# A change to a kernel

A Trainium2 kernel in Tile. Each change is traced through the code before it is run; then its result is given, and at the end why.

## The inputs

From the reference program:

~~~python
kernel_name = 'mk_gnn_ffn_d1_gnn_r8_b6500b'
def setup_inputs(seed: int=0):
    np.random.seed(seed)
    _w = jnp.asarray
    def _rec_inputs():
        import jax
        import jax.numpy as jnp
        _gk = jax.random.key(seed)
        x = -0.0002928 + 1 * jax.random.normal(jax.random.fold_in(_gk, 1), (2048, 256), jnp.float32)
        _s = jax.random.randint(jax.random.fold_in(_gk, 2), (32768,), 0, 2048, jnp.int32)
        _d = jax.random.randint(jax.random.fold_in(_gk, 3), (32768,), 0, 2048, jnp.int32)
        _loop = jnp.arange(2048, dtype=jnp.int32)
        src = jnp.concatenate([_s, _d, _loop])
        dst = jnp.concatenate([_d, _s, _loop])
        _o = jnp.argsort(dst, stable=True)
        src = src[_o]
        dst = dst[_o]
        edge_weight = 0.000469736 + 0.999927 * jax.random.normal(jax.random.fold_in(_gk, 12), (67584,), jnp.float32)
        node_vec1 = jax.random.uniform(jax.random.fold_in(_gk, 13), (2048, 1), jnp.float32, 0.0, 1)
        return (x, src, dst, edge_weight, node_vec1)
    x, src, dst, edge_weight, node_vec1 = _rec_inputs()
    def _L0_gnn_setup():
        import jax, jax.numpy as jnp
        import numpy as np
        IN_FEATURES = 2048
        OUT_FEATURES = 2048
        NNZ = 125000
        BATCH = 256
        key = jax.random.key(seed)
        k1, k2, k3 = jax.random.split(key, 3)
        x = jax.random.normal(k1, (IN_FEATURES, BATCH), dtype=jnp.float32)
        values = jax.random.normal(k2, (NNZ,), dtype=jnp.float32)
        indices = jax.random.randint(k3, (2, NNZ), 0, OUT_FEATURES, dtype=jnp.int64)
        bias = jnp.zeros((OUT_FEATURES, 1), dtype=jnp.float32)
        return {'x': x, 'values': values, 'indices': indices, 'bias': bias}
    _L0_gnn_all = _L0_gnn_setup()
    _L0_gnn_in = {k: v for k, v in _L0_gnn_all.items() if k in ()}
    del _L0_gnn_all
    def _L0_ffn_setup():
        import jax, jax.numpy as jnp
        import numpy as np
        TOP_K = 2
        LN_EPS = 1e-05
        key = jax.random.key(seed)
        ks = jax.random.split(key, 8)
        B, S, D, E, H = (16, 1024, 256, 8, 1024)
        x = jax.random.normal(ks[0], (B, S, D), dtype=jnp.float32)
        Wr = jax.random.normal(ks[1], (D, E), dtype=jnp.float32) * 0.1
        br = jnp.zeros((E,), dtype=jnp.float32)
        ln_g = jnp.ones((E, D), dtype=jnp.float32)
        ln_b = jnp.zeros((E, D), dtype=jnp.float32)
        W1 = jax.random.normal(ks[2], (E, D, H), dtype=jnp.float32) * (1.0 / np.sqrt(D))
        b1 = jnp.zeros((E, H), dtype=jnp.float32)
        W2 = jax.random.normal(ks[3], (E, H, D), dtype=jnp.float32) * (1.0 / np.sqrt(H))
        b2 = jnp.zeros((E, D), dtype=jnp.float32)
        return {'x': x, 'Wr': Wr, 'br': br, 'ln_g': ln_g, 'ln_b': ln_b, 'W1': W1, 'b1': b1, 'W2': W2, 'b2': b2}
    _L0_ffn_all = _L0_ffn_setup()
    _L0_ffn_in = {k: v for k, v in _L0_ffn_all.items() if k in ('Wr', 'br', 'ln_g', 'ln_b', 'W1', 'b1', 'W2', 'b2')}
    del _L0_ffn_all
    return {'x': x, 'src': src, 'dst': dst, 'edge_weight': edge_weight, 'node_vec1': node_vec1, 'L0_ffn_Wr': _L0_ffn_in['Wr'], 'L0_ffn_br': _L0_ffn_in['br'], 'L0_ffn_ln_g': _L0_ffn_in['ln_g'], 'L0_ffn_ln_b': _L0_ffn_in['ln_b'], 'L0_ffn_W1': _L0_ffn_in['W1'], 'L0_ffn_b1': _L0_ffn_in['b1'], 'L0_ffn_W2': _L0_ffn_in['W2'], 'L0_ffn_b2': _L0_ffn_in['b2']}
~~~

## The kernel

This version passes the check below. Parts that the changes do not touch are left out, as marked.

~~~python
from contextlib import ExitStack
from functools import partial
import concourse.bass as bass
import concourse.tile as tile
from concourse import mybir
from concourse._compat import with_exitstack
from concourse.bass import ds
from concourse.masks import make_identity
F32 = mybir.dt.float32
BF16 = mybir.dt.bfloat16
F16 = mybir.dt.float16
I32 = mybir.dt.int32
AF = mybir.ActivationFunctionType
OP = mybir.AluOpType
AX = mybir.AxisListType
PSUM = bass.MemoryType.PSUM
DRAM = bass.MemoryType.DRAM
WAITS = mybir.DependencyInfo(mybir.DependencyClass.Sync, mybir.DependencyReason.DATA)
P = 128
EPS = 1e-5
@with_exitstack
def kernel_body(
    ctx: ExitStack,
    tc: tile.TileContext,
    x: bass.AP,
    src: bass.AP,
    dst: bass.AP,
    edge_weight: bass.AP,
    node_vec1: bass.AP,
    Wr: bass.AP,
    br: bass.AP,
    ln_g: bass.AP,
    ln_b: bass.AP,
    W1: bass.AP,
    b1: bass.AP,
    W2: bass.AP,
    b2: bass.AP,
    out: bass.AP,
):
    nc = tc.nc
    N, D = x.shape
    NE, _, H = W1.shape
    E = src.shape[0]
    NB = N // P
    EJ = E // P
    KD = D // P
    KH = H // P
    GC = 2
    NG = N // GC
    GQ = NG // P
    RK = NB * GC
    GB = P // GC
# ... lines 53 to 58 stand in the diff
    NF = (2 * N // P + NE - 1) // TT
    NU = NF + NE
    DX = D + NE
    RW = D + 4
    AHEAD = 2
    EARLY = 3
    consts = ctx.enter_context(tc.tile_pool(name="consts", bufs=1))
    small = ctx.enter_context(tc.tile_pool(name="small", bufs=2))
# ... lines 67 to 107 stand in the diff
    nc.gpsimd.iota(tok1, pattern=[[P, NB], [0, 4]], base=1, channel_multiplier=1,
                   allow_small_or_imprecise_dtypes=True)
    spare_r = consts.tile([P, TT], F32, name="spare_r")
    nc.gpsimd.iota(spare_r, pattern=[[P, TT]], base=N, channel_multiplier=1,
                   allow_small_or_imprecise_dtypes=True)
    seen = consts.tile([P, NE], F32, name="seen")
    nc.gpsimd.iota(seen, pattern=[[NB, NE]], base=0, channel_multiplier=0,
                   allow_small_or_imprecise_dtypes=True)
    lists = consts.tile([P, P], F32, name="lists")
    slot_e = consts.tile([P, NU], F32, name="slot_e")
    tile_0 = consts.tile([P, TT, NU], F32, name="tile_0")
    slot_i = consts.tile([1, NU + 2], I32, name="slot_i")
    xr_d = dram.tile([N + TS, RW], F32, name="xr_d")
    y_d = dram.tile([N + TS, D], F32, name="y_d")
    cols_d = dram.tile([NE, P, KH + 2 * KD], F32, name="cols_d")
# ... lines 123 to 156 stand in the diff
        less = find.tile([P, GQ, P], F32, name="less")
        l = less[:, q0:q1, :]
        nc.vector.tensor_tensor(l, pf[:, None, :].to_broadcast([P, q1 - q0, P]),
                                col0[:, q0:q1, None].to_broadcast([P, q1 - q0, P]), OP.is_lt)
        nc.vector.tensor_reduce(blk[:, q0:q1], l, AX.X, OP.add)
        nc.vector.tensor_scalar(blk[:, q0:q1], blk[:, q0:q1], -1.0, 0.0, op0=OP.add, op1=OP.max)
        nc.vector.tensor_copy(blk_i[:, q0:q1], blk[:, q0:q1])
        nc.vector.tensor_scalar(mid[:, q0:q1], blk[:, q0:q1], float(EJ), EJ / 2, op0=OP.mult,
                                op1=OP.add)
    def get_run(q):
        runs[q] = find.tile([P, EJ], I32, name="run", bufs=3)
        nc.gpsimd.indirect_dma_start(
            out=runs[q],
            out_offset=None,
            in_=dst.rearrange("(p j) -> p j", p=P),
# ... lines 172 to 180 stand in the diff
        nc.vector.tensor_scalar(at_i[:, q:q + 1], a, float(E - P), None, op0=OP.min)
        wins[q] = []
        for name, t, dt in (("s", src, I32), ("d", dst, I32), ("w", edge_weight, F32)):
            w = find.tile([P, P], dt, name=f"win_{name}", bufs=3)
            nc.gpsimd.indirect_dma_start(
                out=w,
                out_offset=None,
                in_=one_d(t),
                in_offset=bass.IndirectOffsetOnAxis(ap=at_i[:, q:q + 1], axis=0),
            )
            wins[q].append(w)
    def block_stats(bn, mv, t, blocks):
        for b in blocks:
            nc.vector.bn_stats(bn[:, b, :], t[:, b, :D])
            nc.vector.bn_aggr(mv[:, b, :], bn[:, b, :])
    prep = pool("prep", 2)
    keys = pool("keys", 3)
    hotl = pool("hotl", 2)
    hotr = pool("hotr", 2)
    rowsp = pool("rowsp", 3)
    ps_k = pool("ps_k", 1, space=PSUM)
    ps_a = pool("ps_a", 3, space=PSUM)
    two = lambda t, g, n: t[:, g * GH:(g + 1) * GH, None, :].to_broadcast([P, GH, n // 2, 2])
# ... lines 204 to 256 stand in the diff
            ads[cb] = dram.tile([P, NB, P], F32, name="ad", bufs=CB)
        ad_v = ads[cb].rearrange("(m j) b r -> (j b) m r", m=GB // QP)
        ar = rowsp.tile([P, GH // QP, P], F32, name="ar")
        for m0 in range(0, GH // QP, 4):
            pa = ps_a.tile([P, 4, P], F32, name="pa")
            for m in range(4):
                for i in range(3):
                    for j in range(QP):
                        g = (m0 + m) * QP + j
                        nc.tensor.matmul(pa[j * RK:(j + 1) * RK, m, :], hr[:, g, i, :],
                                         hl[:, g, :], start=(i == 0), stop=(i == 2),
                                         tile_position=(0, j * RK))
            nc.scalar.copy(ar[:, m0:m0 + 4, :], pa)
        nc.sync.dma_start(ad_v[:, h * GH // QP:(h + 1) * GH // QP, :], ar)
        if h == 1:
            acs[cb] = (cols_0, cols_1)[cb // CB % 2].tile([P, NB, P], F32, name="ac")
            nc.sync.dma_start(acs[cb], ads[cb])
    def dense(g, b):
        pa = ps_s.tile([P, 2, 512], F32, name="py1")
        for i in range(2):
            for c in range(CB):
                nc.tensor.matmul(pa[:, i, :DX], acs[g * CB + c][:, b + i, :],
                                 xn_sb[:, g * CB + c, :], start=(c == 0), stop=(c == CB - 1))
        return b, pa
    def add(b, pa):
        nc.vector.tensor_add(acc[:, b:b + 2, :], acc[:, b:b + 2, :], pa[:, :, :DX])
    ads, acs = {}, {}
# ... lines 284 to 316 stand in the diff
            q = n // 4
# ... lines 318 to 335 stand in the diff
            make_cols(n, *hots.pop(n))
            g, k = divmod(n - 2 * CB - 1, 2 * CB)
            if g >= 0 and k < 2 * CB - 1:
# ... lines 339 to 347 stand in the diff
                nc.vector.reciprocal(rs, sd)
                shift = small.tile([P, NB], F32, name="shift", bufs=1)
                nc.vector.scalar_tensor_tensor(shift, mv[:, :, 0], -1.0, rs, op0=OP.mult,
                                               op1=OP.mult)
            if n == 1:
                tr = ps_k.tile([P, 3, P], F32, name="pk").rearrange("p a b -> p (a b)")
                nt = NE * KH + 2 * NE * KD + NB
                cols = consts.tile([P, nt], F32, name="cols")
                o = 0
                for rows in (b1_rows, g_rows, be_rows, nv_rows):
                    m = rows.shape[0]
                    nc.tensor.transpose(tr[:, o:o + m], rows, ident[:m, :m])
                    o += m
                for k in range(KD):
                    nc.tensor.matmul(tr[:, nt:nt + NE], ones, wr_sb[:, k, :], start=(k == 0),
                                     stop=(k == KD - 1))
                nc.scalar.copy(cols, tr[:, :nt])
                nv_c = cols[:, NE * (KH + 2 * KD):]
                by_e = consts.tile([P, NE, KH + 2 * KD], F32, name="by_e")
                o = 0
                for lo, m in ((0, KH), (KH, KD), (KH + KD, KD)):
                    nc.vector.tensor_copy(by_e[:, :, lo:lo + m],
                                          cols[:, o:o + NE * m].rearrange("p (e n) -> p e n", n=m))
                    o += NE * m
                nc.sync.dma_start(cols_d.rearrange("e p c -> p e c"), by_e)
                wc = consts.tile([P, KD, NE], F32, name="wc")
# ... lines 374 to 385 stand in the diff
                        nc.tensor.matmul(pl[:, 0, b * NE:(b + 1) * NE], xT[:, 2 * b + k, :],
# ... lines 387 to 394 stand in the diff
                    for k in range(KD):
                        nc.tensor.transpose(pt[:, 2 * b + k, :],
                                            xn_sb[:, b0 + b, k * P:(k + 1) * P], ident)
                xT = rowsp.tile([P, GH // QP, P], F32, name="ar")
                nc.scalar.copy(xT, pt)
            if 6 <= n < 10:
# ... lines 401 to 407 stand in the diff
                nc.vector.tensor_tensor(acc[:, :, D:], xn_sb[:, :, D:],
                                        sd[:, :, None].to_broadcast([P, NB, NE]), OP.mult)
                nc.sync.dma_start(xr_d[N:, :].rearrange("(t p) c -> p t c", p=P),
                                  none[:, None, :].to_broadcast([P, TT, RW]))
                nc.sync.dma_start(y_d[N:, :].rearrange("(t p) d -> p t d", p=P),
                                  none[:, None, :D].to_broadcast([P, TT, D]))
            if n == NH - 3:
                used = small.tile([P, 1], F32, name="used", bufs=1)
                nc.vector.tensor_reduce(used, used_q, AX.X, OP.add)
                used_i = small.tile([1, 1], I32, name="used_i", bufs=1)
                pu = ps_k.tile([P, 3, P], F32, name="pk")[:, 0, :1]
                nc.tensor.matmul(pu, ones, used, start=True, stop=True)
                nc.vector.tensor_copy(used_i, pu[0:1, :])
        for p in late:
            add(*p)
        late = []
    edges.close()
    _, (n_used,) = nc.values_load_multi_w_load_instructions(
        used_i, min_val=0, max_val=E,
        skip_runtime_bounds_check_because="a count of edges",
    )
    xn_d = dram.tile([N, DX], F32, name="xn_d")
    last_g = NB // CB - 1
    with tc.If(n_used < E):
        nc.sync.dma_start(xn_d.rearrange("(b p) d -> p b d", p=P), xn_sb)
        nc.sync.dma_start(acc[:, :, :D], xv)
        for b in range(NB):
            nc.vector.tensor_scalar(acc[:, b, :D], acc[:, b, :D], nv_c[:, b:b + 1], None,
                                    op0=OP.add)
        nc.vector.tensor_tensor(acc[:, :, D:], xn_sb[:, :, D:],
                                sd[:, :, None].to_broadcast([P, NB, NE]), OP.mult)
        for c in range(CB):
            nc.vector.memset(acs[last_g * CB + c], 0.0)
        by_tile = lambda t: t.rearrange("(t p o) -> t p o", p=P, o=1)
        with tc.tile_pool(name="any", bufs=2) as anyp, tc.tile_pool(
            name="ps_any", bufs=2, space=PSUM
        ) as ps_any:
            off = anyp.tile([P, NB], F32, name="off", bufs=1)
            nc.gpsimd.iota(off, pattern=[[-P, NB]], base=0, channel_multiplier=0,
                           allow_small_or_imprecise_dtypes=True)
            with tc.For_i(0, E // P, 1) as t:
                cells = []
                for name, a, dt in (("s_t", src, I32), ("d_t", dst, I32),
# ... lines 451 to 456 left out
                nc.gpsimd.indirect_dma_start(
# ... lines 458 to 460 left out
                    in_offset=bass.IndirectOffsetOnAxis(ap=d_t, axis=0),
# ... lines 462 to 464 left out
                s_b = anyp.tile([P, NB], F32, name="s_b")
                nc.vector.tensor_scalar(s_b, off, s_f, None, op0=OP.add)
                for b in range(NB):
                    hot = anyp.tile([P, P], F32, name="hot")
                    nc.vector.tensor_scalar(hot, iota_p, s_b[:, b:b + 1], w_t, op0=OP.is_equal,
                                            op1=OP.mult)
                    ps = ps_any.tile([P, DX], F32, name="ps")
                    nc.tensor.matmul(ps, hot, g, start=True, stop=True)
                    nc.vector.tensor_add(acc[:, b, :], acc[:, b, :], ps)
    right = lambda name, bufs, **k: ctx.enter_context(
        tc.tile_pool(name=name, bufs=bufs, side="right", reuse_waits="tile", **k))
    NA = 10
    wpool = right("wpool", 1)
    slotp = right("slot", 2)
    ps_x = ctx.enter_context(tc.tile_pool(name="ps_x", bufs=1, side="right", space=PSUM))
    ps_r = ctx.enter_context(tc.tile_pool(name="ps_r", bufs=1, side="right", space=PSUM))
    route_s = ctx.enter_context(ExitStack())
    route = route_s.enter_context(
        tc.tile_pool(name="route", bufs=2, side="right", reuse_waits="tile"))
    def new_set(pool, i, n=TT):
        return (
            pool.tile([P, n, RW], F32, name=f"xs{i}"),
            pool.tile([P, KD, H], F32, name=f"w1_{i}"),
            pool.tile([P, KH, D], F32, name=f"w2_{i}"),
            pool.tile([P, KH + 2 * KD], F32, name=f"ec{i}"),
            pool.tile([P, D], F32, name=f"b2_{i}"),
        )
    def new_head(pool, i, n=TT):
        return (
            pool.tile([P, KD, n * P], F32, name=f"xeT{i}"),
            pool.tile([P, n], F32, name=f"wt{i}"),
            pool.tile([P, n, D], F32, name=f"b2w{i}"),
        )
    class Slot:
# ... lines 499 to 505 stand in the diff
    for i in range(EARLY + NF):
        k = i - EARLY if i - EARLY < LAST else i - EARLY + 2
        if k < NF:
# ... lines 509 to 515 stand in the diff
        counts = ps_r.tile([P, 4, 16, NE], F32, name="counts")
        lists_0 = route.tile([P, P], F32, name="lists_0", bufs=1)
        squares = route.tile([P, NB], F32, name="squares", bufs=1)
        def square(b):
            sq = route.tile([P, D], F32, name="sq")
            nc.scalar.activation(sq, acc[:, b, :D], AF.Square, bias=less_m[:, b:b + 1], scale=1.0,
                                 accum_out=squares[:, b:b + 1])
        def batch(i, b, n):
            return {"i": i, "b": b, "n": n, "full": [P, n, NE]}
        def wide(s, t):
            return t[:, :, None].to_broadcast(s["full"])
        def roots(s):
            s["sd"] = sd2 = route.tile([P, 2, s["n"]], F32, name=f"sd2{s['i']}", bufs=1)
            sq = squares[:, s["b"]:s["b"] + s["n"]]
            nc.scalar.activation(sd2[:, 0, :], sq, AF.Sqrt, bias=eps_sb, scale=1.0 / D)
            nc.scalar.activation(sd2[:, 1, :], sq, AF.Sqrt, bias=eps2_sb, scale=(1.0 + EPS) / D)
        def scales(s):
            b0 = s["b"]
            s["r"] = r = route.tile([P, 2, s["n"]], F32, name=f"r{s['i']}", bufs=1)
            nc.vector.reciprocal(r, s["sd"])
            ms = route.tile([P, s["n"]], F32, name=f"ms{s['i']}", bufs=1)
            nc.vector.tensor_mul(ms, less_m[:, b0:b0 + s["n"]], r[:, 1, :])
            s["rec"] = rec = route.tile([P, s["n"], RW], F32, name=f"rec{s['i']}", bufs=1)
            for j in range(s["n"]):
                nc.scalar.activation(rec[:, j, :D], acc[:, b0 + j, :D], AF.Identity,
                                     bias=ms[:, j:j + 1], scale=r[:, 1, j:j + 1])
            nc.sync.dma_start(y_d[:N, :].rearrange("(b p) d -> p b d", p=P)[:, b0:b0 + s["n"], :],
                              acc[:, b0:b0 + s["n"], :D])
        def logits(s):
            s["z"] = z = route.tile(s["full"], F32, name=f"z{s['i']}", bufs=1)
            nc.vector.tensor_mul(z, acc[:, s["b"]:s["b"] + s["n"], D:], wide(s, s["r"][:, 0, :]))
            nc.vector.tensor_add(z, z, br_sb[:, None, :].to_broadcast(s["full"]))
            s["top"] = route.tile([P, 2, s["n"]], F32, name=f"top{s['i']}", bufs=1)
            s["hit"] = route.tile([P, s["n"], 2, NE], F32, name=f"hit{s['i']}", bufs=1)
        def best(s, i):
            top, hit, rec, z = s["top"], s["hit"], s["rec"], s["z"]
            io = iota_p[:, None, :NE].to_broadcast(s["full"])
# ... lines 553 to 555 left out
            nc.vector.scalar_tensor_tensor(other, other, float(NE), io, op0=OP.mult, op1=OP.add)
            nc.vector.tensor_reduce(rec[:, :, D + i], other, AX.X, OP.min)
            nc.vector.tensor_tensor(hit[:, :, i, :], io,
                                    rec[:, :, D + i:D + i + 1].to_broadcast(s["full"]), OP.is_equal)
            if i == 0:
                nc.vector.scalar_tensor_tensor(z, hit[:, :, 0, :], -3.0e38, z, op0=OP.mult,
                                               op1=OP.add)
        def count(s):
# ... lines 564 to 570 left out
            nc.vector.tensor_reduce(more, sel.rearrange("p b e -> p e b"), AX.X, OP.add)
# ... lines 572 to 574 left out
        def sum_counts(s):
# ... lines 576 to 578 left out
            nc.tensor.matmul(pc, ones_b, seen_b[:, None, :].to_broadcast(s["full"]), start=False,
# ... lines 580 to 584 left out
            nc.tensor.matmul(s["all"], ones_b, s["seen_t"], start=True, stop=True)
# ... lines 586 to 590 left out
        def set_shares(s):
            e, rec = s["odds"], s["rec"]
            both = route.tile([P, s["n"]], F32, name=f"both{s['i']}", bufs=1)
            nc.vector.tensor_scalar(both, e, 1.0, None, op0=OP.add)
            nc.vector.reciprocal(rec[:, :, D + 2], both)
            nc.vector.tensor_mul(rec[:, :, D + 3], e, rec[:, :, D + 2])
            nc.sync.dma_start(
                xr_d[:N, :].rearrange("(b p) c -> p b c", p=P)[:, s["b"]:s["b"] + s["n"], :], rec)
        def places(s):
            at_e = route.tile([P, s["n"], 2, NE], F32, name=f"at_e{s['i']}", bufs=1)
            nc.vector.tensor_tensor(at_e, s["hit"],
                                    s["pc"][:, :, None, :].to_broadcast([P, s["n"], 2, NE]), OP.mult)
            place = route.tile([P, s["n"] * 2], F32, name=f"place{s['i']}", bufs=1)
            nc.vector.tensor_reduce(place, at_e.rearrange("p b i e -> p (b i) e"), AX.X, OP.add)
            place_i = route.tile([P, s["n"] * 2], I32, name=f"place_i{s['i']}", bufs=1)
            nc.vector.tensor_copy(place_i, place)
            spots_i = route.tile([P, 2, s["n"] * 2], I32, name=f"spots_i{s['i']}", bufs=1)
            nc.vector.tensor_scalar(spots_i[:, 0], place_i, P - 1, None, op0=OP.bitwise_and)
            nc.vector.tensor_scalar(spots_i[:, 1], place_i, 7, None, op0=OP.arith_shift_right)
            s["spots"] = spots = route.tile([P, 2, s["n"] * 2, 2], F16, name=f"spots{s['i']}", bufs=1)
            nc.vector.tensor_copy(spots, spots_i[:, :, :, None].to_broadcast([P, 2, s["n"] * 2, 2]))
        def enlist(s):
# ... lines 613 to 615 left out
            each = iota_h[:, None, :].rearrange("p o (a t) -> p o a t", t=2).to_broadcast(hot)
            in_lo = route.tile([P, 2 * NA, P], F16, name="in_lo", bufs=1)[:, :n, :]
            nc.vector.tensor_tensor(split(in_lo), s["spots"][:, 0, :, None, :].to_broadcast(hot),
                                    each, OP.is_equal)
            in_hi = route.tile([P, 2 * NA, P], F16, name="in_hi", bufs=1)[:, :n, :]
            nc.vector.tensor_tensor(split(in_hi), s["spots"][:, 1, :, None, :].to_broadcast(hot),
                                    each, OP.is_equal)
            tk = tok1[:, s["b"]:s["b"] + s["n"], :].rearrange("p b (i t) -> p (b i) t", t=2)
            nc.vector.tensor_tensor(split(in_hi), split(in_hi), tk[:, :, None, :].to_broadcast(hot),
                                    OP.mult)
# ... lines 626 to 632 left out
        def choose(s):
            pos = route.tile([P, NA], F32, name="pos", bufs=1)
            nc.vector.scalar_tensor_tensor(pos, s["pc"][:, :, 0], 1.0, s["sel"][:, :, 0],
                                           op0=OP.add, op1=OP.mult)
            for h in range(2):
                j = slice(h * NA // 2, (h + 1) * NA // 2)
                n = [P, NA // 2, TS]
                nc.vector.tensor_tensor(chosen[:, j, :], pos[:, j, None].to_broadcast(n),
                                        place1[:, None, :].to_broadcast(n), OP.is_equal)
        def choose_rows(s):
            pt = ps_x.tile([P, KD, TS], F32, name="px")
            for j in range(NA):
                for k in range(KD):
                    nc.tensor.matmul(pt[:, k, :], s["rec"][:, j, k * P:(k + 1) * P],
                                     chosen[:, j, :], start=(j == 0 and k == 0),
                                     stop=(j == NA - 1 and k == KD - 1))
            return pt
        def early(ps):
            nc.vector.tensor_tensor(flags[:, 1:1 + EARLY], ps[:, :EARLY], enough[:, :EARLY],
                                    OP.is_ge)
            tk = route.tile([P, EARLY, TT], F32, name="tk_0", bufs=1)
            nc.vector.tensor_tensor(
                tk, listed[:, 0, :].rearrange("p (e t) -> p e t", e=NE)[:, :EARLY, :TT],
                flags[:, 1:1 + EARLY, None].to_broadcast([P, EARLY, TT]), OP.mult)
            to = route.tile([P, EARLY, TT], F32, name="to_0", bufs=1)
            nc.vector.scalar_tensor_tensor(to, tk, 0.5,
                                           spare_r[:, None, :].to_broadcast([P, EARLY, TT]),
                                           op0=OP.is_lt, op1=OP.mult)
            for u in (1, 0, 2):
                nc.vector.scalar_tensor_tensor(tos[whole[u].to], tk[:, u, :], -1.0, to[:, u, :],
                                               op0=OP.add, op1=OP.max)
                get_rows(whole[u], n=NA * P)
            nc.scalar.copy(lists_0, listed[:, 0, :])
        def slots(ps):
            small_t = lambda name, dt=F32: route.tile([P, NE], dt, name=name, bufs=1)
            flag = flags[:, 1:1 + NE]
            tiles_i = small_t("tiles_i", I32)
            nc.vector.tensor_tensor(tiles_i, ps, over, OP.add)
            nc.vector.tensor_scalar(tiles_i, tiles_i, 7, None, op0=OP.arith_shift_right)
            odd_i = small_t("odd_i", I32)
            nc.vector.tensor_scalar(odd_i, tiles_i, 1, None, op0=OP.bitwise_and)
            tiles = route.tile([P, NE + 1], F32, name="tiles", bufs=1)
# ... lines 675 to 679 left out
            nc.vector.scalar_tensor_tensor(n_of[:, 0, :], even, 0.5, flag, op0=OP.mult,
# ... lines 681 to 685 left out
            nc.vector.tensor_scalar(skip[:, 0, :], skip[:, 0, :], float(TT), float(NB),
                                    op0=OP.mult, op1=OP.add)
            nc.vector.tensor_sub(skip[:, 1, :NE - 1], tiles[:, 1:NE], tiles[:, :NE - 1])
            nc.vector.scalar_tensor_tensor(skip[:, 1, :NE - 1], skip[:, 1, :NE - 1], float(NB),
                                           n_of[:, 1, :NE - 1], op0=OP.add, op1=OP.subtract)
            past = route.tile([P, NU, NE - 1], F32, name="past", bufs=1)
            spans = ((0, slice(0, NF)), (1, slice(NF, NU)))
            for i, r in spans:
                n = [P, r.stop - r.start, NE - 1]
                nc.vector.tensor_tensor_scan(upto[:, i, :], ones[:, :NE], n_of[:, i, :], 0.0,
                                             op0=OP.mult, op1=OP.add)
                nc.vector.tensor_tensor(
                    past[:, r, :], iota_p[:, :n[1], None].to_broadcast(n),
                    upto[:, i, None, :NE - 1].to_broadcast(n), OP.is_ge)
            nc.vector.tensor_reduce(slot_e, past, AX.X, OP.add)
            nc.vector.tensor_copy(slot_i[:, :NU], slot_e[0:1, :])
            nc.vector.tensor_copy(slot_i[:, NU:], upto[0:1, :, NE - 1])
            for i, r in spans:
                n = [P, r.stop - r.start, NE - 1]
                nc.vector.tensor_tensor(past[:, r, :], past[:, r, :],
                                        skip[:, i, None, :NE - 1].to_broadcast(n), OP.mult)
            skipped = route.tile([P, NU], F32, name="skipped", bufs=1)
            nc.vector.tensor_reduce(skipped, past, AX.X, OP.add)
            nc.vector.scalar_tensor_tensor(skipped[:, :NF], flag[:, :1].to_broadcast([P, NF]),
                                           float(TT), skipped[:, :NF], op0=OP.mult, op1=OP.add)
            nc.vector.scalar_tensor_tensor(skipped[:, NF:], tiles[:, :1].to_broadcast([P, NE]),
                                           -1.0, skipped[:, NF:], op0=OP.add, op1=OP.add)
            nc.vector.tensor_tensor(tile_0, tile_0,
                                    skipped[:, None, :].to_broadcast([P, TT, NU]), OP.add)
        nc.gpsimd.iota(tile_0[:, :, :NF], pattern=[[1, TT], [TT, NF]], base=0,
                       channel_multiplier=0, allow_small_or_imprecise_dtypes=True)
        nc.gpsimd.iota(tile_0[:, :, NF:], pattern=[[1, TT], [1, NE]], base=0,
                       channel_multiplier=0, allow_small_or_imprecise_dtypes=True)
        over = route.tile([P, NE], F32, name="over", bufs=1)
        nc.gpsimd.iota(over, pattern=[[-N, NE]], base=P - 1, channel_multiplier=0,
                       allow_small_or_imprecise_dtypes=True)
        enough = route.tile([P, NE], F32, name="enough", bufs=1)
        nc.gpsimd.iota(enough, pattern=[[N, NE]], base=TS, channel_multiplier=0,
                       allow_small_or_imprecise_dtypes=True)
# ... lines 725 to 727 left out
        nc.gpsimd.iota(place1, pattern=[[1, TS]], base=1, channel_multiplier=0,
                       allow_small_or_imprecise_dtypes=True)
        chosen = route.tile([P, NA, TS], F32, name="chosen", bufs=1)
        def get_weights(s, e1, e2, e3, e4):
            xs, w1, w2, ec, b2r = sets[s.set]
# ... lines 733 to 746 left out
        def load_slot(s):
            e = ds(offs[s.i], 1)
            tk = slotp.tile([P, TT], F32, name="tk")
            for t in range(s.n):
                pick = slotp.tile([P, P], F32, name="pick", bufs=1)
                nc.vector.scalar_tensor_tensor(pick, iota_p, tile_0[:, t, s.i:s.i + 1], lists,
                                               op0=OP.is_equal, op1=OP.mult,
                                               accum_out=tk[:, t:t + 1])
# ... lines 755 to 777 left out
        def set_weights(s):
            xs, w1, w2, ec, b2r = sets[s.set]
# ... lines 780 to 788 left out
        def layer_1(s, between={}):
            xs, w1, w2, ec, b2r = sets[s.set]
            xeT = heads[s.head][0]
            hT = slotp.tile([P, KH, TS], F32, name="hT")
            for c in range(KH):
# ... lines 794 to 799 left out
                nc.scalar.activation(hT[:, c, :s.n * P], ph, AF.Gelu, bias=ec[:, c:c + 1],
                                     scale=1.0)
            return hT
        def layer_2(s, hT, put, between={}):
            w2 = sets[s.set][2]
# ... lines 805 to 808 left out
                py = ps_y.tile([P, D], F32, name="py")
# ... lines 810 to 899 left out
        _, offs = nc.values_load_multi_w_load_instructions(
# ... lines 901 to 908 left out
        more_w = ctx.enter_context(tc.tile_pool(name="more_w", bufs=1, reuse_waits="tile"))
# ... lines 910 to 918 left out
    _, (n_whole, n_half) = nc.values_load_multi_w_load_instructions(
        slot_i[0:1, NU:NU + 2], min_val=0, max_val=NF,
        skip_runtime_bounds_check_because="the sums of the experts' slots",
    )
    at = lambda ss, i: ss[i] if i < len(ss) else None
# ... lines 924 to 964 left out
~~~

## The check

Each version is built for the chip and then run in the instruction-level simulator with its race detector on. The run must end, and the outputs must be finite and agree with the reference within bounds. A version can fail by a data race, a semaphore race, a deadlock, NaN or inf, wrong values, a read of memory that it has not written, or a refusal by the build. The simulator fills memory that was never written with NaN and refuses most reads of bytes that still belong to an earlier tile. Tile gives a tile its slot at its first write; tiles of one tag take their slots in the order in which the code first writes them, while other ready work may be reordered; a deadlock over slots is found when the kernel is built.

## Change 1, to the kernel above

~~~diff
--- before.py
+++ after.py
@@ -53,6 +53,9 @@
     GH = GB // 2
     QP = P // RK
     CB = 4
+    STEP = E // NG
+    BACK = 4 * STEP
+    RUN_0 = 2 * BACK + P
     TS = 256
     TT = TS // P
     SURE = (2 * N // P - NE) // TT
@@ -67,41 +70,76 @@
     dram = ctx.enter_context(tc.tile_pool(name="dram", bufs=1, space=DRAM))
     gnn = ctx.enter_context(ExitStack())
     xpool = gnn.enter_context(tc.tile_pool(name="xpool", bufs=1))
-    first_i = xpool.tile([P, 1], I32, name="first_i")
-    nc.sync.dma_start(first_i, dst.rearrange("(p j) -> p j", p=P)[:, 0:1])
     acc = consts.tile([P, NB, DX], F32, name="acc")
     xv = x.rearrange("(b p) d -> p b d", p=P)
     xn_sb = xpool.tile([P, NB, DX], F32, name="xn_sb")
-    for q in range(4):
+    cols_1 = gnn.enter_context(tc.tile_pool(name="cols_1", bufs=CB))
+    ps_s = gnn.enter_context(tc.tile_pool(name="ps_s", bufs=2, space=PSUM))
+    edges = gnn.enter_context(ExitStack())
+    cols_0 = edges.enter_context(tc.tile_pool(name="cols_0", bufs=CB))
+    pool = lambda name, bufs, **k: edges.enter_context(tc.tile_pool(name=name, bufs=bufs, **k))
+    find = pool("find", 1)
+    eps_sb = consts.tile([P, 1], F32, name="eps_sb")
+    nc.vector.memset(eps_sb, EPS)
+    warm_s = small.tile([P, 1], F32, name="warm_s", bufs=1)
+    nc.scalar.activation(warm_s, eps_sb, AF.Sqrt)
+    run_0 = find.tile([P, RUN_0], I32, name="run_0")
+    part = lambda a, o, s, m, n: bass.AP(tensor=a.tensor, offset=a.offset + o, ap=[[s, m], [1, n]])
+    nf = BACK // STEP
+    nc.sync.dma_start(run_0[16:, :], part(dst, 16 * STEP - BACK, STEP, P - 16, RUN_0))
+    nc.scalar.dma_start(run_0[:nf, :], part(dst, 0, 0, nf, RUN_0))
+    nc.scalar.dma_start(run_0[nf:16, :], part(dst, 0, STEP, 16 - nf, RUN_0))
+    first_i = find.tile([P, 1], I32, name="first_i")
+    nc.sync.dma_start(first_i, dst.rearrange("(p j) -> p j", p=P)[:, 0:1])
+    wr_sb = consts.tile([P, KD, NE], F32, name="wr_sb")
+    nv_rows = small.tile([NB, P], F32, name="nv_rows", bufs=1)
+    b1_rows = small.tile([NE * KH, P], F32, name="b1_rows", bufs=1)
+    g_rows = small.tile([NE * KD, P], F32, name="g_rows", bufs=1)
+    be_rows = small.tile([NE * KD, P], F32, name="be_rows", bufs=1)
+    br_sb = consts.tile([P, NE], F32, name="br_sb")
+    def get_x(eng, q):
         s = slice(q * NB // 4, (q + 1) * NB // 4)
-        (nc.sync, nc.scalar)[q % 2].dma_start(acc[:, s, :D], xv[:, s, :])
-    nv_rows = small.tile([NB, P], F32, name="nv_rows", bufs=1)
+        eng.dma_start(acc[:, s, :D], xv[:, s, :])
+    get_x(nc.sync, 0)
+    get_x(nc.scalar, 1)
+    get_x(nc.sync, 2)
+    nc.sync.dma_start(wr_sb, Wr.rearrange("(k p) e -> p k e", p=P))
+    nc.sync.dma_start(b1_rows, b1.rearrange("e (c p) -> (e c) p", p=P))
+    get_x(nc.scalar, 3)
     nc.sync.dma_start(nv_rows, node_vec1.rearrange("(b p) o -> b (p o)", p=P))
-    b1_rows = small.tile([NE * KH, P], F32, name="b1_rows", bufs=1)
-    nc.sync.dma_start(b1_rows, b1.rearrange("e (c p) -> (e c) p", p=P))
-    g_rows = small.tile([NE * KD, P], F32, name="g_rows", bufs=1)
     nc.sync.dma_start(g_rows, ln_g.rearrange("e (k p) -> (e k) p", p=P))
-    be_rows = small.tile([NE * KD, P], F32, name="be_rows", bufs=1)
     nc.sync.dma_start(be_rows, ln_b.rearrange("e (k p) -> (e k) p", p=P))
-    wr_sb = consts.tile([P, KD, NE], F32, name="wr_sb")
-    nc.scalar.dma_start(wr_sb, Wr.rearrange("(k p) e -> p k e", p=P))
-    br_sb = consts.tile([P, NE], F32, name="br_sb")
-    nc.scalar.dma_start(br_sb, bass.AP(tensor=br.tensor, offset=br.offset, ap=[[0, P], [1, NE]]))
+    nc.sync.dma_start(br_sb, bass.AP(tensor=br.tensor, offset=br.offset, ap=[[0, P], [1, NE]]))
+    col0 = consts.tile([P, GQ], F32, name="col0")
+    nc.gpsimd.iota(col0, pattern=[[GC * P, GQ]], base=0, channel_multiplier=GC,
+                   allow_small_or_imprecise_dtypes=True)
+    mid = find.tile([P, GQ], F32, name="mid")
+    nc.gpsimd.iota(mid[:, 0:1], pattern=[[0, 1]], base=-BACK, channel_multiplier=STEP,
+                   allow_small_or_imprecise_dtypes=True)
+    iota_p = consts.tile([P, P], F32, name="iota_p")
+    nc.gpsimd.iota(iota_p, pattern=[[1, P]], base=0, channel_multiplier=0,
+                   allow_small_or_imprecise_dtypes=True)
     ident = consts.tile([P, P], F32, name="ident")
     make_identity(nc, ident)
+    colp = consts.tile([P, GQ], F32, name="colp")
+    nc.vector.tensor_scalar(colp, col0, 1.0, -0.5, op0=OP.mult, op1=OP.add)
+    nc.vector.tensor_scalar(mid[:, 0:1], mid[:, 0:1], 0.0, RUN_0 / 2, op0=OP.max, op1=OP.add)
+    col16 = consts.tile([P, GQ], F32, name="col16")
+    nc.vector.tensor_scalar(col16, col0, -float(NB), None, op0=OP.mult)
+    colm = consts.tile([P, GQ], F32, name="colm")
+    nc.vector.tensor_scalar(colm, col0, -1.0, -0.5, op0=OP.mult, op1=OP.add)
+    c15 = consts.tile([P, 1], F32, name="c15")
+    nc.vector.memset(c15, 1.5)
+    ones = consts.tile([P, P], F32, name="ones")
+    nc.vector.memset(ones, 1.0)
+    iota_b = consts.tile([P, P], BF16, name="iota_b")
+    nc.vector.tensor_copy(iota_b, iota_p)
     jp = consts.tile([P, P], I32, name="jp")
     nc.gpsimd.iota(jp, pattern=[[1, P]], base=0, channel_multiplier=-1)
     before = consts.tile([P, P], BF16, name="before")
     nc.vector.tensor_scalar(before, jp, 0.0, None, op0=OP.is_gt)
-    ones = consts.tile([P, P], F32, name="ones")
-    nc.vector.memset(ones, 1.0)
     ones_b = consts.tile([P, P], BF16, name="ones_b")
     nc.vector.memset(ones_b, 1.0)
-    iota_p = consts.tile([P, P], F32, name="iota_p")
-    nc.gpsimd.iota(iota_p, pattern=[[1, P]], base=0, channel_multiplier=0,
-                   allow_small_or_imprecise_dtypes=True)
-    eps_sb = consts.tile([P, 1], F32, name="eps_sb")
-    nc.vector.memset(eps_sb, EPS)
     eps2_sb = consts.tile([P, 1], F32, name="eps2_sb")
     nc.vector.memset(eps2_sb, EPS * EPS)
     tok1 = consts.tile([P, NB, 4], F16, name="tok1")
@@ -123,34 +161,14 @@
     none = consts.tile([P, RW], F32, name="none")
     nc.vector.memset(none, 0.0)
     nc.vector.memset(none[:, D:D + 2], -1.0)
-    iota_b = consts.tile([P, P], BF16, name="iota_b")
-    nc.vector.tensor_copy(iota_b, iota_p)
     iota_h = consts.tile([P, P], F16, name="iota_h")
     nc.vector.tensor_copy(iota_h, iota_p)
-    col0 = consts.tile([P, GQ], F32, name="col0")
-    nc.gpsimd.iota(col0, pattern=[[GC * P, GQ]], base=0, channel_multiplier=GC,
-                   allow_small_or_imprecise_dtypes=True)
-    col16 = consts.tile([P, GQ], F32, name="col16")
-    nc.vector.tensor_scalar(col16, col0, -float(NB), None, op0=OP.mult)
-    colm = consts.tile([P, GQ], F32, name="colm")
-    nc.vector.tensor_scalar(colm, col0, -1.0, -0.5, op0=OP.mult, op1=OP.add)
-    colp = consts.tile([P, GQ], F32, name="colp")
-    nc.vector.tensor_scalar(colp, col0, 1.0, -0.5, op0=OP.mult, op1=OP.add)
-    c15 = consts.tile([P, 1], F32, name="c15")
-    nc.vector.memset(c15, 1.5)
-    cols_1 = gnn.enter_context(tc.tile_pool(name="cols_1", bufs=CB))
-    ps_s = gnn.enter_context(tc.tile_pool(name="ps_s", bufs=2, space=PSUM))
-    edges = gnn.enter_context(ExitStack())
-    cols_0 = edges.enter_context(tc.tile_pool(name="cols_0", bufs=CB))
-    pool = lambda name, bufs, **k: edges.enter_context(tc.tile_pool(name=name, bufs=bufs, **k))
-    find = pool("find", 1)
     one_d = lambda t: t.rearrange("(e o) -> e o", o=1)
     wins = [None] * GQ
-    runs = [None] * GQ
+    runs = [run_0] + [None] * (GQ - 1)
     used_q = find.tile([P, GQ], F32, name="used_q")
     blk = find.tile([P, GQ], F32, name="blk")
     blk_i = find.tile([P, GQ], I32, name="blk_i")
-    mid = find.tile([P, GQ], F32, name="mid")
     at = find.tile([P, GQ], F32, name="at")
     at_i = find.tile([P, GQ], I32, name="at_i")
     def find_blocks(pf, q0, q1):
@@ -172,9 +190,9 @@
             in_offset=bass.IndirectOffsetOnAxis(ap=blk_i[:, q:q + 1], axis=0),
         )
     def count_before(q):
-        sign = find.tile([P, EJ], BF16, name="sign")
-        nc.scalar.activation(sign, runs[q], AF.Sign, bias=colp[:, q:q + 1], scale=-1.0,
-                             accum_out=at[:, q:q + 1])
+        sign = find.tile([P, RUN_0], BF16, name="sign")
+        nc.scalar.activation(sign[:, :runs[q].shape[1]], runs[q], AF.Sign, bias=colp[:, q:q + 1],
+                             scale=-1.0, accum_out=at[:, q:q + 1])
     def get_win(q):
         a = at[:, q:q + 1]
         nc.vector.scalar_tensor_tensor(a, a, 0.5, mid[:, q:q + 1], op0=OP.mult, op1=OP.add)
@@ -204,53 +222,75 @@
     pair = lambda n: iota_b[:, None, :n].rearrange("p o (n t) -> p o n t", t=2) \
                                         .to_broadcast([P, GH, n // 2, 2])
     parts = {}
+    def low_key(q):
+        b_i = prep.tile([P, P], I32, name="b_i")
+        nc.vector.tensor_scalar(b_i, wins[q][0], 7, None, op0=OP.arith_shift_right)
+        f = prep.tile([P, 2, P], F32, name="f")
+        nc.vector.scalar_tensor_tensor(f[:, 0, :], b_i, -float(P), wins[q][0], op0=OP.mult,
+                                       op1=OP.add)
+        return b_i, f
+    def high_key(q, b_i, f):
+        cl = prep.tile([P, P], F32, name="cl")
+        nc.scalar.activation(cl, wins[q][1], AF.Identity, bias=col16[:, q:q + 1],
+                             scale=float(NB))
+        nc.vector.tensor_tensor(f[:, 1, :], cl, b_i, OP.add)
     def keys_of(q):
-        s_i, d_i, _ = wins[q]
-        cl = prep.tile([P, P], F32, name="cl")
-        nc.scalar.activation(cl, d_i, AF.Identity, bias=col16[:, q:q + 1], scale=float(NB))
-        b_i = prep.tile([P, P], I32, name="b_i")
-        nc.vector.tensor_scalar(b_i, s_i, 7, None, op0=OP.arith_shift_right)
-        f = prep.tile([P, 2, P], F32, name="f")
-        nc.vector.scalar_tensor_tensor(f[:, 0, :], b_i, -float(P), s_i, op0=OP.mult, op1=OP.add)
-        nc.vector.tensor_tensor(f[:, 1, :], cl, b_i, OP.add)
+        b_i, f = low_key(q)
+        high_key(q, b_i, f)
         return f
-    def turn_keys(q, f):
-        pk = ps_k.tile([P, 3, P], F32, name="pk")
-        for i in range(2):
-            nc.tensor.transpose(pk[:, i, :], f[:, i, :], ident)
+    def turn_key(q, f, i):
+        if i == 0:
+            parts[q] = (keys.tile([P, 2, P, 2], BF16, name="k2"), None,
+                        ps_k.tile([P, 3, P], F32, name="pk"))
+        k2, _, pk = parts[q]
+        nc.tensor.transpose(pk[:, i, :], f[:, i, :], ident)
+        nc.scalar.copy(k2[:, i], pk[:, i, :, None].to_broadcast([P, P, 2]))
+    def turn_weights(q):
+        k2, _, pk = parts[q]
         nc.tensor.transpose(pk[:, 2, :], wins[q][2], ident)
         w2 = keys.tile([P, P, 3, 2], BF16, name="w2")
         nc.scalar.copy(w2[:, :, 0, :], pk[:, 2, :, None].to_broadcast([P, P, 2]))
-        k2 = keys.tile([P, 2, P, 2], BF16, name="k2")
-        for i in range(2):
-            nc.scalar.copy(k2[:, i], pk[:, i, :, None].to_broadcast([P, P, 2]))
         parts[q] = (k2, w2, pk[:, 2, :])
+    def count_own(q):
         own = prep.tile([P, P], F32, name="own")
         nc.scalar.activation(own, wins[q][1], AF.Abs, bias=colm[:, q:q + 1], scale=1.0)
         nc.scalar.activation(own, own, AF.Relu, bias=c15, scale=-1.0,
                              accum_out=used_q[:, q:q + 1])
+    def turn_keys(q, f):
+        turn_key(q, f, 0)
+        turn_key(q, f, 1)
+        turn_weights(q)
+        count_own(q)
     def next_part(q, i):
         k2, w2, rest = parts[q]
         r = prep.tile([P, P], F32, name=f"r{i}")
         nc.vector.tensor_tensor(r, rest, w2[:, :, i - 1, 0], OP.subtract)
         nc.scalar.copy(w2[:, :, i, :], r[:, :, None].to_broadcast([P, P, 2]))
         parts[q] = (k2, w2, r)
-    def make_hots(n):
-        k2, w2, _ = parts[n // 4]
-        g = n % 4
+    def make_hl(n):
+        k2, g = parts[n // 4][0], n % 4
         hl = hotl.tile([P, GH, P], BF16, name="hl")
         nc.vector.tensor_tensor(hl.rearrange("p g (n t) -> p g n t", t=2),
                                 two(k2[:, 0], g, P), pair(P), OP.is_equal)
+        return hl
+    def make_eq(n):
+        k2, g = parts[n // 4][0], n % 4
         eq = hotr.tile([P, GH, RK], BF16, name="eq")
         nc.vector.tensor_tensor(eq.rearrange("p g (n t) -> p g n t", t=2),
                                 two(k2[:, 1], g, RK), pair(RK), OP.is_equal)
+        return eq
+    def make_hr(n, eq):
+        w2, g = parts[n // 4][1], n % 4
         hr = hotr.tile([P, GH, 3, RK], BF16, name="hr")
         w = w2[:, g * GH:(g + 1) * GH].rearrange("p g i t -> p (g i) t")
         nc.vector.tensor_tensor(
             hr.rearrange("p g i (n t) -> p (g i) n t", t=2),
             eq[:, :, None, :].to_broadcast([P, GH, 3, RK]),
             w[:, :, None, :].to_broadcast([P, GH * 3, RK // 2, 2]), OP.mult)
-        return hl, hr
+        return hr
+    def make_hots(n):
+        hl = make_hl(n)
+        return hl, make_hr(n, make_eq(n))
     def make_cols(n, hl, hr):
         cb, h = n // 2, n % 2
         if h == 0:
@@ -284,33 +324,35 @@
     ET = mybir.EngineType
     ALL = {ET.DVE, ET.Pool, ET.PE, ET.Activation, ET.SP}
     with tc.manual_schedule(engines=ALL):
+        bn = small.tile([P, NB, 6], F32, name="bn", bufs=1)
+        mv = small.tile([P, NB, 2], F32, name="mv", bufs=1)
+        count_before(0)
+        get_win(0)
         first = find.tile([P, 1], F32, name="first")
         nc.vector.tensor_copy(first, first_i)
         diag = find.tile([P, P], F32, name="diag")
         nc.vector.tensor_scalar(diag, ident, first, None, op0=OP.mult)
         pf = ps_s.tile([P, 2, 512], F32, name="py1")[:, 0, :P]
         nc.tensor.matmul(pf, ones, diag, start=True, stop=True)
-        find_blocks(pf, 0, 1)
-        get_run(0)
         find_blocks(pf, 1, GQ)
         get_run(1)
-        bn = small.tile([P, NB, 6], F32, name="bn", bufs=1)
-        mv = small.tile([P, NB, 2], F32, name="mv", bufs=1)
-        block_stats(bn, mv, acc, range(0, 4))
-        count_before(0)
-        get_win(0)
-        block_stats(bn, mv, acc, range(4, 8))
-        count_before(1)
-        get_win(1)
         get_run(2)
         get_run(3)
-        block_stats(bn, mv, acc, range(8, 10))
-        turn_keys(0, keys_of(0))
-        f1 = keys_of(1)
+        b_i, f = low_key(0)
+        turn_key(0, f, 0)
+        block_stats(bn, mv, acc, range(0, 1))
+        high_key(0, b_i, f)
+        turn_key(0, f, 1)
+        hl = make_hl(0)
+        turn_weights(0)
         next_part(0, 1)
+        eq = make_eq(0)
         next_part(0, 2)
-        turn_keys(1, f1)
-        hots = {0: make_hots(0)}
+        block_stats(bn, mv, acc, range(1, 2))
+        hots = {0: (hl, make_hr(0, eq))}
+        count_before(1)
+        count_own(0)
+        get_win(1)
         late = []
         NH = 2 * NB
         for n in range(NH):
@@ -318,18 +360,27 @@
             if n + 1 < NH:
                 hots[n + 1] = make_hots(n + 1)
             f = None
+            if n == 1:
+                f = keys_of(1)
+                fq = 1
+            if n == 2:
+                next_part(1, 1)
+                next_part(1, 2)
             if n % 4 == 0 and q + 1 < GQ:
                 if q + 2 < GQ:
                     count_before(q + 2)
-                next_part(q + 1, 1)
+                if q:
+                    next_part(q + 1, 1)
             elif n % 4 == 1 and q + 1 < GQ:
                 if q + 2 < GQ:
                     get_win(q + 2)
                     if q + 4 < GQ:
                         get_run(q + 4)
-                next_part(q + 1, 2)
+                if q:
+                    next_part(q + 1, 2)
             elif n % 4 == 3 and q + 2 < GQ:
                 f = keys_of(q + 2)
+                fq = q + 2
             for p in late:
                 add(*p)
             late = []
@@ -339,9 +390,10 @@
                 for b in range(2 * k, 2 * k + (4 if k == 2 * CB - 2 else 2), 2):
                     late.append(dense(g, b))
             if f is not None:
-                turn_keys(q + 2, f)
-            if n == 0:
-                block_stats(bn, mv, acc, range(10, NB))
+                turn_keys(fq, f)
+            if n < 4:
+                block_stats(bn, mv, acc, range(max(4 * n, 2), 4 * n + 4))
+            if n == 3:
                 sd = small.tile([P, NB], F32, name="sd", bufs=1)
                 nc.scalar.activation(sd, mv[:, :, 1], AF.Sqrt, bias=eps_sb, scale=1.0)
                 rs = small.tile([P, NB], F32, name="rs", bufs=1)
@@ -374,12 +426,12 @@
                 nc.vector.scalar_tensor_tensor(
                     wc, tr[:, None, nt:nt + NE].to_broadcast([P, KD, NE]), -1.0 / D, wr_sb,
                     op0=OP.mult, op1=OP.add)
-            if 2 <= n < 6:
-                for b in range(4 * (n - 2), 4 * (n - 1)):
+            if 4 <= n < 8:
+                for b in range(4 * (n - 4), 4 * (n - 3)):
                     nc.scalar.activation(xn_sb[:, b, :D], acc[:, b, :D], AF.Identity,
                                          bias=shift[:, b:b + 1], scale=rs[:, b:b + 1])
-            if 4 <= n < 8:
-                b0 = 4 * (n - 4)
+            if 6 <= n < 10:
+                b0 = 4 * (n - 6)
                 pl = ps_s.tile([P, 2, 512], F32, name="py1")
                 for b in range(4):
                     for k in range(KD):
@@ -387,8 +439,8 @@
                                          wc[:, k, :], start=(k == 0), stop=(k == KD - 1))
                 nc.scalar.copy(xn_sb[:, b0:b0 + 4, D:],
                                pl[:, 0, :4 * NE].rearrange("p (b e) -> p b e", e=NE))
-            if 3 <= n < 7:
-                b0 = 4 * (n - 3)
+            if 5 <= n < 9:
+                b0 = 4 * (n - 5)
                 pt = ps_s.tile([P, 2, 512], F32, name="py1").rearrange("p a (b r) -> p (a b) r",
                                                                        r=P)
                 for b in range(4):
@@ -401,7 +453,7 @@
                 for b in range(4 * (n - 6), 4 * (n - 5)):
                     nc.scalar.activation(acc[:, b, :D], acc[:, b, :D], AF.Identity,
                                          bias=nv_c[:, b:b + 1], scale=1.0)
-            if n == 8:
+            if n == 10:
                 less_m = small.tile([P, NB], F32, name="less_m", bufs=1)
                 nc.vector.scalar_tensor_tensor(less_m, mv[:, :, 0], -1.0, nv_c, op0=OP.mult,
                                                op1=OP.subtract)
@@ -499,7 +551,7 @@
         def __init__(self, i, n, set_, to, head_, early=False):
             self.i, self.n, self.set, self.to, self.head, self.early = i, n, set_, to, head_, early
     sets = [new_set(wpool, i) for i in range(AHEAD + 1)]
-    tos = [wpool.tile([P, TT], I32, name=f"to_i{i}") for i in range(AHEAD + 7)]
+    tos = [wpool.tile([P, TT], I32, name=f"to_i{i}") for i in range(AHEAD + 8)]
     heads = [new_head(wpool, i) for i in range(2)]
     LAST = SURE - EARLY - 2
     whole = []
@@ -509,7 +561,7 @@
             whole.append(Slot(k if i >= EARLY else i, TT, i % len(sets), i % (AHEAD + 2), i % 2,
                               i < EARLY))
     finals = [Slot(LAST + i, TT, 3 + i, AHEAD + 2 + i, 2 + i) for i in range(2)]
-    halves = [Slot(NF + i, 1, 5 + i if i < 2 else (i - 2) % 3, AHEAD + 4 + i % 3, 4 + i % 2)
+    halves = [Slot(NF + i, 1, 5 + i if i < 2 else (i - 2) % 3, AHEAD + 4 + i % 4, 4 + i % 2)
               for i in range(NE)]
     with tc.manual_schedule(engines=ALL - {ET.Pool}):
         listed = ps_r.tile([P, 2, P], F32, name="listed")
~~~

### Trace

1. The diff, hunk by hunk.
- Constants: STEP, BACK and RUN_0 are added.
- Setup: pools move up. `run_0` and `first_i` go into `find`, the loads of x and the rows are reordered, and `mid[:, 0:1]`, `colp`, `col16`, `colm`, `c15` and `iota_b` are built earlier.
- `runs[0]` becomes `run_0`, and `sign` widens to RUN_0.
- `turn_keys` is split into `turn_key`, `turn_weights` and `count_own`; `make_hots` is split too. Tags `pk`, `k2`, `w2`, `hl`, `eq`, `hr` are touched.
- Preamble: `get_run(0)` is gone, and part 1's keys leave the preamble.
- Loop: `keys_of(1)` and `turn_keys(1)` run at n = 1, `next_part(1, ..)` at n = 2. Stats spread over n = 0..3 and `sd` is at n = 3. Normalisation moves to n = 4..7, transposes to 5..8, logits to 6..9, and the `less_m` block to n = 10.
- `tos` grows by one; `halves` rotate through four.

2. Constants: N = 2048, D = 256, NE = 8, DX = 264, E = 67584, NB = 16, NG = 1024, GQ = 8, CB = 4, NH = 32. STEP = 66, BACK = 264, RUN_0 = 2*264 + 128 = 656.

3. Do the three `run_0` loads agree with `mid`? Partition p should start at max(0, 66p - 264). Rows 16..127 start at 1056 - 264 = 792 with step 66, so row 16 has 792 and row 127 has 8118, ending at 8774 < 67584. Rows 0..3 start at 0 with step 0. Rows 4..15 start at 0 with step 66, so row 15 has 726 = 990 - 264. `mid` is max(66p - 264, 0) + 328. The sign sum is 2*less - 656, so half of it plus `mid` is start + less. All 128 rows are filled and the arithmetic is exact.

4. What if the true boundary lies outside a row's 656 entries? Row 127's boundary has a spread of about 84 positions against 264, so a miss is rare. A miss lowers the sum from `count_own`, and `with tc.If(n_used < E)` recomputes everything. Values are not at risk here.

5. Is column 0 of `blk_i` read now that `find_blocks(pf, 1, GQ)` skips it? Only `get_run(q)` reads it, and q is 1..7 now. `first_i` is loaded before `first` reads it. `at[:, 0:1]` is written by `count_before(0)` before `get_win(0)`.

6. Slots of `run`, three. Runs 1, 2, 3 take them in the preamble. `get_run(4)` at n = 1 replaces run 1, whose reader `count_before(1)` is in the preamble. `get_run(5)` at n = 5 replaces run 2, counted at n = 0. `get_run(7)` at n = 13 replaces run 4, counted at n = 8. Windows: `get_win(3)` at n = 5 replaces window 0, whose last reader `count_own(0)` is in the preamble; `get_win(4)` at n = 9 replaces window 1, last read at n = 1. Both rotations hold.

7. Tag `pk`: `ps_k = pool("ps_k", 1, space=PSUM)`, one slot. Part 0: `turn_key(0, f, 0)` writes it first, and `turn_weights(0)` leaves `pk[:, 2, :]` as the rest that `next_part(0, 1)` reads, still in the preamble. After that the rest is an SBUF tile `r1`. The slot is free when the loop begins.

8. Part 1 at n = 1: `f = keys_of(1)`, `fq = 1`, then `turn_keys(fq, f)` writes a second `pk` tile and stores `parts[1] = (k2, w2, pk[:, 2, :])`. Is this rest consumed at n = 1? The `n % 4 == 1` arm calls `next_part(q + 1, 2)` only `if q`, and q = 0. The reader is `next_part(1, 1)` under `if n == 2`. So part 1's `pk` stays live until n = 2.

9. Later in the same trip n = 1, the unchanged block runs `tr = ps_k.tile([P, 3, P], F32, name="pk")` and transposes `b1_rows` and the others into it. It has the same tag and needs the one slot, so its first PE write must wait until part 1's tile is released. That needs the vector `tensor_tensor(r, rest, ...)` of n = 2. In the old order `next_part(1, 1)` ran at n = 0, before this block.

10. Can that subtraction go ahead? The code stands in `tc.manual_schedule(engines=ALL)`, with DVE, PE and Activation all in `ALL`, so each keeps code order. Before n = 2, the vector queue has `nc.vector.tensor_copy(by_e[...], cols[...])`. `cols` comes from `nc.scalar.copy(cols, tr[:, :nt])`, and `tr` comes from the PE transposes that wait for the slot. The cycle is: PE transpose into `tr` waits for `next_part(1, 1)`; that stands behind the `by_e` copy; that waits for `cols`; that waits for `tr`. The `wc` operation on `tr` blocks the vector queue in the same way. No data decides it.

11. The shifted normalisation: blocks 4(n-4).. are normalised at n = 4..7, and the bias add to `acc` for 4(n-6).. runs at n = 6..9, after its read. Transposes at 5..8 follow, and logits at n = 6..9 read the `xT` of the preceding trip. Stats cover blocks 0 and 1 in the preamble, then 2..3, 4..7, 8..11 and 12..15, so `sd` at n = 3 has all sixteen.

12. Is `acc[:, :, D:]` ready for the first `add`? `divmod(n - 9, 8)` gives g = 0, k = 0 at n = 9, so `dense(0, 0)` goes into `late`. At n = 10, `add(*p)` reads and writes `acc[:, 0:2, :]`, all 264 columns, near the top of the trip. The block that first writes `acc[:, :, D:]` has moved from n = 8 to the end of n = 10. The x loads fill only `:D`. This is a read of never written bytes, and the first sum would then be overwritten. It is a second fault, met only if the kernel could be built and run.

13. `tos` has 10 tiles. Whole slots use 0..3, finals 4..5, halves 6..9, so every index is in range. `run_0` adds 2624 bytes per partition and `sign` 256; the total cannot be formed from the printed lines.

14. Ranking: the single-slot `pk` cycle at n = 1 is certain and is found over slots while the kernel is built. The uninitialised read at n = 10 needs a running kernel, so it ranks second. The forecast is a deadlock at build.

Verdict before the run: it deadlocks (chance of passing: 2 in 100).

### Result

The version deadlocked.

~~~text
DeadlockException: Deadlock detected!
Tile pk_547 (needed by I-549, InstMatmult from kernel.py::411) is waiting for a slot of tag 'pk' (without tag= or offset=, a tile's tag is its name) of pool 'ps_k' (bufs=1); all of that tag's slots are held by pk_528.
If the tiles on a line above must be live at the same time, raise bufs= for their tag or give some of them another tag.
  line 1013, in kernel: with tile.TileContext(nc) as tc:
~~~

## Trying a fix

Steps 8 to 10 found it: pk_528 is part 1's tile, pk_547 is `tr`, and ps_k has bufs=1. A repair can place `tr` after `next_part(1, 1)` and before part 2's keys: n = 2. Step 12's late `less_m` block needs n = 9.

~~~diff
--- before.py
+++ after.py
@@ -402,5 +402,5 @@
                 nc.vector.scalar_tensor_tensor(shift, mv[:, :, 0], -1.0, rs, op0=OP.mult,
                                                op1=OP.mult)
-            if n == 1:
+            if n == 2:
                 tr = ps_k.tile([P, 3, P], F32, name="pk").rearrange("p a b -> p (a b)")
                 nt = NE * KH + 2 * NE * KD + NB
@@ -454,5 +454,5 @@
                     nc.scalar.activation(acc[:, b, :D], acc[:, b, :D], AF.Identity,
                                          bias=nv_c[:, b:b + 1], scale=1.0)
-            if n == 10:
+            if n == 9:
                 less_m = small.tile([P, NB], F32, name="less_m", bufs=1)
                 nc.vector.scalar_tensor_tensor(less_m, mv[:, :, 0], -1.0, nv_c, op0=OP.mult,
~~~

At n = 2 the subtraction precedes `tr`, whose readers precede part 2's `pk` at n = 3. `wc` and `nv_c` are first needed at n = 6. At n = 9 the last logits are copied before `acc[:, :, D:]` is written, and the first add follows at n = 10. The new order leaves no printed slot cycle. Left-out lines and the added SBUF bytes of `run_0` and `sign` remain the risk, a modest one. Chance of passing: 85 in 100.

The patched version passed the check.

The pass confirms that the two edits together build and run correctly; neither was tested alone, and the patched version was not run on a chip. The patch cures the deadlock and keeps the whole change, only moving the `tr` block one trip later and the `less_m` block one trip earlier. The code shows another place, which was not tried: `next_part(1, 1)` right after `turn_keys(fq, f)` at n = 1. The forecast's open risk, left-out lines and space, did not bite.

## Why change 1 failed

A tile that needs the only slot of its tag waits for the last reader of the tile that holds it, and that reader may not stand, on a queue kept in code order, behind the new tile's own readers or behind other work that waits for the new tile. The message gives the slot, the code the order. Before the change, `next_part(1, 1)` ran at n = 0, ahead of `tr`.

The second rule is that every column an addition reads has to be written first. The old `n == 8` block filled `acc[:, :, D:]` before the first `add` at n = 10.

On a chip. The build stops while the instructions are being ordered, so no program exists and nothing reaches a chip.

The trace in hindsight. Steps 8 to 10 hold and decided the case.

Step 12's second fault is in the printed code, but the deadlock kept the failing version from running, so its message neither confirms nor refutes it. The patched version does not have it, since `if n == 9:` writes those columns after the last logits copy and before the first `add`.

Step 13 left the space total open, and step 4 rested on a fallback that is partly left out. The patched version's pass settles the space; it does not show whether the fallback was taken.

To carry over. When a change moves a reader of a single-slot tile to a later trip of a manually ordered loop, list every other tile of that tag written in between. Check whether their readers, or other work that waits for them, stand ahead of the moved reader on its queue.
